# Convolution, bucketed attention, feed-forward and top-two expert layers over token groups

A Trainium2 kernel in raw Bass, and a series of changes to it. Each change is traced through the code, then its result is given.

Sixteen batch rows are processed in four groups of four. `schedule()` builds one list, `ORDER`, of head, stage and MoE entries: a group has eighteen head/stage slots and twenty MoE slots, MoE turn t holds slot t - 18g of group g, and up to two turns fit in a tick. Every compute engine walks the same `ORDER` and issues its own part of each entry, and semaphores counted per group, chunk or pair order the engines. Most SBUF buffers are rings of two indexed by `g % 2`, so groups 0 and 2 share storage, as do 1 and 3. On PE, `lend` records which semaphore count frees a shared PSUM bank and `take` waits for it, while the MoE products go to `H` and `Y` under their own waits.

## The inputs

The reference program's inputs, by name, type and shape:

~~~text
x: float32 [16, 256, 64]
L0_tok_w: float32 [5, 1, 64]
L0_tok_b: float32 [64]
L0_tok_gamma: float32 [64]
L0_tok_beta: float32 [64]
L0_tok_alpha: float32 [64]
L0_attn_rotations: float32 [1, 64, 4, 4]
L0_attn_norm1_g: float32 [64]
L0_attn_norm1_b: float32 [64]
L0_attn_q_w: float32 [64, 64]
L0_attn_kv_w: float32 [64, 128]
L0_attn_norm2_g: float32 [64]
L0_attn_norm2_b: float32 [64]
L0_attn_fc1_w: float32 [64, 256]
L0_attn_fc1_b: float32 [256]
L0_attn_fc2_w: float32 [256, 64]
L0_attn_fc2_b: float32 [64]
L0_ffn_Wr: float32 [64, 8]
L0_ffn_W1s: float32 [64, 256]
L0_ffn_b1s: float32 [256]
L0_ffn_W2s: float32 [256, 64]
L0_ffn_b2s: float32 [64]
L0_ffn_W1p: float32 [8, 64, 256]
L0_ffn_b1p: float32 [8, 256]
L0_ffn_W2p: float32 [8, 256, 64]
L0_ffn_b2p: float32 [8, 64]
~~~

## The kernel

This version passes the check below. Parts that the changes do not touch are left out, as marked.

~~~python
from contextlib import ExitStack
import numpy as np
import concourse.bass as bass
from concourse import mybir
F32 = mybir.dt.float32
F16 = mybir.dt.float16
U32 = mybir.dt.uint32
ALU = mybir.AluOpType
ACT = mybir.ActivationFunctionType
AX = mybir.AxisListType.X
P = 128
C = 64
E = 8
FF = 256
NB, T2 = 16, 256
T = T2 // 2
GN_EPS = 1e-3
LN_EPS = 1e-5
TAPS = 5
HASHES, BUCKETS, HEADS = 4, 8, 8
M = HASHES * BUCKETS
GB = 4
GROUPS = NB // GB
TOK = GB * T
PAIRS = E // 2
CHUNKS = 2 + 2 * E
STEPS = CHUNKS // 2
MASKED = float(2.0 ** 100)
TINY = 1e-30
FULL = 8192.0
STAGE_SLOTS = 18
STAGE_AT = (0, 10, 20, 30)
MOE_RATE = 2
STEP_SLOT = [2 * k + 3 for k in range(STEPS - 1)] + [CHUNKS]
Z_SLOT = [STEP_SLOT[2 + 2 * j] for j in range(PAIRS)]
MBC_SLOT = {4: (0, 1), 5: (2, 3)}
LAST = CHUNKS + 1
MOE_STRIDE = CHUNKS
def schedule():
    order, tick, turn = [], 0, 0
    turns = [[(g, turn - MOE_STRIDE * g) for g in range(GROUPS) if 0 <= turn - MOE_STRIDE * g <= LAST]
             for turn in range(MOE_STRIDE * (GROUPS - 1) + LAST + 1)]
    while turn < len(turns):
        stages = [(g, tick - STAGE_AT[g]) for g in range(GROUPS) if 0 <= tick - STAGE_AT[g] < STAGE_SLOTS]
        order += [("head", g, slot) for g, slot in stages]
        for k in range(MOE_RATE if stages or tick < STAGE_AT[-1] else 1):
            if turn < len(turns) and all(tick >= STAGE_AT[g] + STAGE_SLOTS for g, _ in turns[turn]):
                order += [("moe", g, slot) for g, slot in turns[turn]]
                turn += 1
            if k == 0:
                order += [("stage", g, slot) for g, slot in stages]
        tick += 1
    return order
ORDER = schedule()
def expert(n):
    return (n - 2) // 4 * 2 + (n - 2) % 2
def part(n):
    return (n - 2) // 2 % 2
def columns(sections):
    at, starts = 0, {}
    for name, width in sections:
        starts[name] = at
        at += width
    return starts, at
STEM, N_STEM = columns([("conv_w", TAPS * C), ("conv_b", C), ("gamma", C), ("beta", C), ("alpha", C), ("fc2_b", C)])
EARLY, N_EARLY = columns([
    ("b1p", 2 * E), ("b1s", 2), ("fc1_b", 2), ("b2p", PAIRS), ("b2s", 1), ("g1", 1), ("b1", 1), ("g2", 1), ("b2", 1),
    ("q", C), ("rot", 16), ("fc1", FF), ("wr", E), ("kv", 2 * C),
    ("ident", P), ("fold", C), ("hmask", HEADS), ("vmask", 2 * C), ("pri", BUCKETS), ("iota", E), ("sel", PAIRS * P),
    ("kcol", 1)])
LATE, N_LATE = columns([("w1s", FF), ("w1p", E * FF), ("fc2", 2 * C), ("w2s", 2 * C), ("w2p", E * 2 * C)])
def constants():
    p = np.arange(P)[:, None]
    hmask = np.zeros((P, HEADS), np.float32)
    hmask[:C] = p[:C] // 8 == np.arange(HEADS)
    hmask[C] = 1.0
    chan = np.arange(C)[None, :]
    kcol = np.zeros((P, 1), np.float32)
    kcol[C], kcol[C + 1] = MASKED, -MASKED
    return {
        "ident": np.eye(P),
        "fold": np.tile(np.eye(C), (2, 1)),
        "hmask": hmask,
        "vmask": np.concatenate([p // M + 4 * h == chan // 8 for h in range(2)], 1),
        "pri": np.tile(8.0 - np.arange(BUCKETS), (P, 1)),
        "iota": np.tile(np.arange(E), (P, 1)),
        "sel": np.concatenate([(p % 8 == 2 * j + np.arange(P)[None, :] // C) & (p < 16) for j in range(PAIRS)], 1),
        "kcol": kcol,
    }
def build(nc, xp, stem_d, early_d, late_d, out):
    (WQ, WROT, WFC1, WR, W1S, W1P), NW = (0, 64, 96, 352, 360, 616), 616 + E * FF
    SEGS = [(WQ, C), (WROT, 32), (WFC1, FF), (WR, E), (W1S, FF), (W1P, E * FF)]
    HEAD = 4
    ctx = ExitStack()
    with ctx:
        def sb(name, shape, dt=F32):
            return ctx.enter_context(nc.sbuf_tensor(name, shape, dt))
        def ring(name, shape, dt=F32):
            pair = [sb(f"{name}{k}", shape, dt) for k in range(2)]
            return lambda g: pair[g % 2]
        stem = sb("stem", [P, N_STEM])
        early = sb("early", [P, N_EARLY])
        late = sb("late", [P, N_LATE])
        ident16 = sb("ident16", [P, P], F16)
        sel16 = sb("sel16", [16, PAIRS, P], F16)
        ones_mean = sb("ones_mean", [P, P])
        ones_row = sb("ones_row", [1, P])
        nhalf = sb("nhalf", [P, 8])
        x_taps = sb("x_taps", [P, GROUPS, GB, TAPS * C])
        prod = sb("prod", [P, GB, TAPS * C])
        y_all = sb("y_all", [P, NB, C])
        wall = sb("wall", [P, WR])
        w_hi = sb("w_hi", [P, NW], F16)
        w_lo = sb("w_lo", [P, NW], F16)
        w_amax = sb("w_amax", [P, 6])
        w_max = sb("w_max", [P, 6])
        w_some = sb("w_some", [P, 6])
        w_pow = sb("w_pow", [P, 6])
        w_scale = sb("w_scale", [P, 6])
        w_inv = sb("w_inv", [P, 6])
        inv_q = sb("inv_q", [P, 1])
        inv_r = sb("inv_r", [P, 1])
        gb1 = sb("gb1", [C, C + 1])
        kaug = sb("kaug", [C + 2, C + 1])
        vaug = sb("vaug", [C + 2, C])
        bq = sb("bq", [C, 1])
        brot = sb("brot", [1, GB, HASHES, 2, 4])
        bfc1 = sb("bfc1", [P, 2])
        ysum = ring("ysum", [P, GB])
        yc = ring("yc", [P, GB, C])
        ysq = ring("ysq", [P, GB, C])
        sqs = ring("sqs", [P, GB])
        gve = ring("gve", [P, GB])
        grstd = ring("grstd", [P, GB])
        h1 = ring("h1", [P, GB, C])
        st = ring("st", [P, 3, GB, 6])
        mv = ring("mv", [P, 3, GB, 2])
        vv1 = ring("vv1", [P, 2, GB])
        rr1 = ring("rr1", [P, 2, GB])
        vv2 = ring("vv2", [P, GB])
        rr2 = ring("rr2", [P, GB])
        vv3 = ring("vv3", [P, GB])
        rr3 = ring("rr3", [P, GB])
        xhat = ring("xhat", [P, GB, C + 1])
        xa = ring("xa", [P, GB, C])
        xs1 = ring("xs1", [P, GB, 2, C], F16)
        xT1 = ring("xT1", [P, TOK], F16)
        qT = ring("qT", [C + 1, TOK])
        rmax = ring("rmax", [P, GB * HASHES])
        req = ring("req", [P, GB * HASHES, BUCKETS])
        rfirst = ring("rfirst", [P, GB * HASHES])
        oh = ring("oh", [P, GB, M])
        cnt = ring("cnt", [P, 1])
        rcnt = ring("rcnt", [P, 1])
        pooled = ring("pooled", [P, C + 2])
        pT = ring("pT", [C + 2, GB, 4, M])
        kbd = ring("kbd", [C + 1, GB, HEADS, M])
        vbd = ring("vbd", [P, GB, 2, P])
        smax = ring("smax", [P, GB * HEADS])
        sexp = ring("sexp", [P, GB * HEADS, M])
        eT = ring("eT", [P, GB * 2, P])
        rden = ring("rden", [P, GB, HEADS])
        r = ring("r", [P, GB, C])
        rb = ring("rb", [P, GB, C])
        yhat = ring("yhat", [P, GB, C])
        xs2 = ring("xs2", [P, GB, 2, C], F16)
        xT2 = ring("xT2", [P, TOK], F16)
        fg = ring("fg", [P, 2, TOK])
        h2 = ring("h2", [P, GB, C])
        xf = ring("xf", [P, GB, C])
        xs3 = ring("xs3", [P, GB, 2, C], F16)
        xT3 = ring("xT3", [P, TOK], F16)
        v8 = sb("v8", [P, GB, 8])
# ... lines 174 to 186 left out
        def bank(name, shape):
            return ctx.enter_context(nc.psum_tensor(name, shape, F32))
        H = bank("H", [P, 2, 512])
        Y = bank("Y", [P, 2, 512])
        S = bank("S", [P, 2, 512])
# ... lines 192 to 194 left out
        names = """
# ... lines 196 to 199 left out
            oh pool_ps pooled pt_ps pT kv_ps kvbd scores ssub sexp et_ps eT pv_ps r rb
            vv2 rr2 yhat yh yl xt2_ps xT2 fc1_ps fg fc2_ps h2 vv3 rr3 xf xh3 xl3 xt3_ps xT3
            moe_step router best th_in th ms maskt_ps maskT mbc_ps mbc
            mm1 gelu mm2 zsum_init z zadd folded ot stored0 stored1 stored2 stored3
        """.split()
        s = {n: ctx.enter_context(nc.semaphore(n)) for n in names}
        class Chain:
            def __init__(self, eng, sem):
                self.eng, self.sem, self.n = eng, sem, 0
            def link(self, ins):
                self.n += 1
                ins.then_inc(self.sem, 1)
                self.eng.wait_ge(self.sem, self.n)
        def bc(ap, axis, shape):
            return ap.unsqueeze(axis).to_broadcast(shape)
        def sec(name, n, rows=P):
            return early[0:rows, EARLY[name]:EARLY[name] + n]
        def stem_row(name):
            return bc(stem[:, STEM[name]:STEM[name] + C], 1, [P, GB, C])
        def seg_src(k):
            at, n = SEGS[k]
            if k < 3:
                return wall[:, at:at + n]
            return sec("wr", n) if k == 3 else late[:, LATE["w1s" if k == 4 else "w1p"]:][:, 0:n]
        def late_w(name, *dims):
            return late[:, LATE[name]:LATE[name] + int(np.prod(dims)) * C]
# ... lines 226 to 228 left out
        CW = stem[:, STEM["conv_w"]:STEM["conv_w"] + TAPS * C]
        stored = [s[f"stored{g}"] for g in range(GROUPS)]
        x_in = [s[f"x_in{g}"] for g in range(GROUPS)]
        XROW = xp.shape[1] * C
        block = ctx.enter_context(nc.Block())
        @block.sync
        def _(sp):
            for g in range(GROUPS):
                src = bass.AP(xp.tensor, g * GB * XROW, [[2 * C, P], [XROW, GB], [1, TAPS * C]])
                sp.dma_start(x_taps[:, g, :, :], src).then_inc(x_in[g], 16)
                if g == 0:
                    sp.dma_start(late[:, :], late_d).then_inc(s["late_in"], 16)
            for g in range(GROUPS):
                sp.wait_ge(s["ot"], g + 1)
                sp.dma_start(out[GB * g:GB * g + GB].rearrange("b t c -> t b c"), ot(g)[:, :, :]).then_inc(stored[g], 16)
            for g in range(GROUPS):
                sp.wait_ge(stored[g], 16)
        @block.gpsimd
        def _(pool):
# ... lines 248 to 253 left out
            def conv_piece(g, k):
# ... lines 255 to 263 left out
                elif k == 7:
                    chain.link(pool.tensor_tensor(prod[:, :, 0:64], prod[:, :, 0:64], prod[:, :, 256:320], ALU.add))
                else:
                    ins = pool.tensor_tensor(y_all[:, GB * g:GB * g + GB, :], prod[:, :, 0:64], stem_row("conv_b"), ALU.add)
                    ins.then_inc(s["conv_rest"], 1)
                    pool.wait_ge(s["conv_rest"], g)
            def rsqrt(ready, out_ap, in_ap, exponent, done, g):
                pool.wait_ge(s[ready], g + 1)
                pool.tensor_tensor(out_ap, in_ap, exponent, ALU.pow).then_inc(s[done], 1)
            def split_low(xs, full, high, done, g):
                pool.wait_ge(s[high], g + 1)
                pool.tensor_tensor(xs[:, :, 1, :], full, xs[:, :, 0, :], ALU.subtract).then_inc(s[done], 1)
            def moe(g, slot):
                for j in range(PAIRS):
                    if slot == Z_SLOT[j]:
                        if j == 0:
                            pool.wait_ge(s["zsum_init"], g + 1)
                        else:
                            pool.wait_ge(s["zadd"], PAIRS * g + j)
                        pool.wait_ge(s["z"], PAIRS * g + j + 1)
                        pool.tensor_tensor(zsum(g)[:, :], zsum(g)[:, :], zt[:, j % 2, :], ALU.add).then_inc(s["zadd"], 1)
            def stage(g, slot):
                if slot == 3:
                    rsqrt("gve", grstd(g)[:, :], gve(g)[:, :], nhalf[:, 0:GB], "grstd", g)
                elif slot == 4:
                    rsqrt("vv1", rr1(g)[:, :, :], vv1(g)[:, :, :], nhalf[:, :].rearrange("p (k b) -> p k b", k=2), "rr1", g)
                elif slot == 5:
                    split_low(xs1(g), xhat(g)[:, :, 0:C], "xh1", "xl1", g)
                elif slot == 6:
                    chain.link(pool.tensor_tensor(rb(g)[:, :, :], h1(g)[:, :, :], stem_row("fc2_b"), ALU.add))
                elif slot == 12:
                    rsqrt("vv2", rr2(g)[:, :], vv2(g)[:, :], nhalf[:, 0:GB], "rr2", g)
                elif slot == 13:
                    split_low(xs2(g), yhat(g)[:, :, :], "yh", "yl", g)
                elif slot == 14:
                    pool.tensor_tensor(rb(g)[:, :, :], rb(g)[:, :, :], r(g)[:, :, :], ALU.add).then_inc(s["rb"], 1)
                elif slot == 15:
                    rsqrt("vv3", rr3(g)[:, :], vv3(g)[:, :], nhalf[:, 0:GB], "rr3", g)
                elif slot == 16:
                    split_low(xs3(g), xf(g)[:, :, :], "xh3", "xl3", g)
            def maxima(lo, hi, ready, done):
                pool.wait_ge(s[ready], 1)
                pool.partition_all_reduce(w_max[:, lo:hi], w_amax[:, lo:hi], P, bass.bass_isa.ReduceOp.max).then_inc(s[done], 1)
            maxima(0, HEAD, "amax_head", "wmax_head")
            pieces = [(g, k) for g in range(1, GROUPS) for k in range(9)]
            for part_, g, slot in ORDER:
                if part_ == "head":
                    continue
                (moe if part_ == "moe" else stage)(g, slot)
                if part_ == "stage" and pieces:
                    conv_piece(*pieces.pop(0))
                    if g == 0 and slot < 3:
                        conv_piece(*pieces.pop(0))
                        conv_piece(*pieces.pop(0))
                if (part_, g, slot) == ("stage", 0, 8):
                    maxima(HEAD, 6, "amax_rest", "wmax_rest")
        @block.scalar
        def _(act):
            act.dma_start(stem[:, :], stem_d).then_inc(s["stem_in"], 16)
            act.dma_start(early[:, :], early_d).then_inc(s["early_in"], 16)
            def high_parts(lo, hi, scaled, done):
                act.wait_ge(s[scaled], 1)
                for k in range(lo, hi):
                    at, n = SEGS[k]
                    ins = act.activation(w_hi[:, at:at + n], seg_src(k), ACT.Copy, scale=w_scale[:, k:k + 1])
                ins.then_inc(s[done], 1)
            def copy(ready, out_ap, in_ap, done, g):
                act.wait_ge(s[ready], g + 1)
                act.activation(out_ap, in_ap, ACT.Copy).then_inc(s[done], 1)
            def moe(g, slot):
                if slot < CHUNKS:
                    n = CHUNKS * g + slot
                    act.wait_ge(s["mm1"], n + 1)
                    if n >= 4:
                        act.wait_ge(s["mm2"], (n - 4) // 2 + 1)
                    shared = slot < 2
                    col = EARLY["b1s"] + slot if shared else EARLY["b1p"] + 2 * expert(slot) + part(slot)
                    act.activation(g_ring[:, n % 4, :], H[:, n % 2, :], ACT.Gelu, bias=early[:, col:col + 1],
                                   scale=w_inv[:, 4:5] if shared else w_inv[:, 5:6]).then_inc(s["gelu"], 1)
                if slot == 1:
                    act.wait_ge(s["th_in"], g + 1)
                    act.activation(th[:, :], dlt[:, :], ACT.Tanh, scale=inv_r[:, 0:1]).then_inc(s["th"], 1)
                if slot == 3:
                    copy("maskt_ps", maskT[:, :], U16[0:16, 0:TOK], "maskT", g)
                for j in MBC_SLOT.get(slot, ()):
                    if g > 0:
                        act.wait_ge(s["z"], PAIRS * (g - 1) + j + 1)
                    act.wait_ge(s["mbc_ps"], PAIRS * g + j + 1)
                    act.activation(mbc[:, j, :], S[:, j % 2, :], ACT.Copy).then_inc(s["mbc"], 1)
                if slot == STEP_SLOT[0] + 1:
                    if g >= 2:
                        act.wait_ge(s["folded"], g - 1)
                    act.wait_ge(s["mm2"], STEPS * g + 1)
                    act.activation(zsum(g)[:, :], Y[:, 0, :], ACT.Identity, bias=sec("b2s", 1)).then_inc(s["zsum_init"], 1)
            def stage(g, slot):
                if slot == 1:
                    act.wait_ge(s["yc"], g + 1)
                    act.activation(ysq(g)[:, :, :], yc(g)[:, :, :], ACT.Square).then_inc(s["ysq"], 1)
                elif slot == 5:
                    copy("xhat", xs1(g)[:, :, 0, :], xhat(g)[:, :, 0:C], "xh1", g)
                elif slot == 8:
                    copy("pt_ps", pT(g)[:, :, :, :], Tb[0:C + 2, 0:P].rearrange("c (b m) -> c b m", b=GB).unsqueeze(2)
                         .to_broadcast([C + 2, GB, 4, M]), "pT", g)
                elif slot == 10:
                    act.wait_ge(s["ssub"], g + 1)
                    act.activation(sexp(g)[:, :, :], sexp(g)[:, :, :], ACT.Exp).then_inc(s["sexp"], 1)
                elif slot == 11:
                    copy("et_ps", eT(g)[:, :, :].rearrange("p a b -> p (a b)"), S[:, :, :].rearrange("p a b -> p (a b)"),
                         "eT", g)
                elif slot == 13:
                    copy("yhat", xs2(g)[:, :, 0, :], yhat(g)[:, :, :], "yh", g)
                elif slot == 16:
                    copy("xf", xs3(g)[:, :, 0, :], xf(g)[:, :, :], "xh3", g)
            def head(g, slot):
                if slot == 6:
                    copy("xt1_ps", xT1(g)[:, :], U16[:, 0:TOK], "xT1", g)
                elif slot == 7:
                    act.wait_ge(s["q_ps"], g + 1)
                    act.activation(qT(g)[0:C, :], S[0:C, 0, :], ACT.Identity, bias=bq[:, 0:1],
                                   scale=inv_q[0:C, 0:1]).then_inc(s["qT"], 1)
                elif slot == 14:
                    copy("xt2_ps", xT2(g)[:, :], U16[:, 0:TOK], "xT2", g)
                elif slot == 15:
                    for c in range(2):
                        act.wait_ge(s["fc1_ps"], 2 * g + c + 1)
                        act.activation(fg(g)[:, c, :], S[:, c, :], ACT.Gelu, bias=bfc1[:, c:c + 1],
                                       scale=w_inv[:, 2:3]).then_inc(s["fg"], 1)
                elif slot == 17:
                    if g >= 2:
                        act.wait_ge(s["mm1"], CHUNKS * (g - 1))
                    copy("xt3_ps", xT3(g)[:, :], U16[:, 0:TOK], "xT3", g)
            for part_, g, slot in ORDER:
                {"head": head, "stage": stage, "moe": moe}[part_](g, slot)
                if (part_, g, slot) == ("stage", 0, 1):
                    high_parts(0, HEAD, "scale_head", "hi_head")
                if (part_, g, slot) == ("stage", 0, 8):
                    high_parts(HEAD, 6, "scale_rest", "hi_rest")
        @block.vector
        def _(dve):
            prep = Chain(dve, s["prep_step"])
            chain = Chain(dve, s["stage_step"])
            mchain = Chain(dve, s["moe_step"])
            def maxima(lo, hi, done):
                for k in range(lo, hi):
                    ins = dve.tensor_reduce(w_amax[:, k:k + 1], seg_src(k), AX, ALU.max, apply_absolute_value=True)
                ins.then_inc(s[done], 1)
            def scales(lo, hi, ready, done):
                dve.wait_ge(s[ready], 1)
                prep.link(dve.tensor_scalar(w_some[:, lo:hi], w_max[:, lo:hi], TINY, None, ALU.max))
                prep.link(dve.tensor_scalar(w_pow[:, lo:hi].bitcast(U32), w_some[:, lo:hi].bitcast(U32), 0x7F800000, None,
                                            ALU.bitwise_and))
                prep.link(dve.tensor_scalar(w_inv[:, lo:hi], w_pow[:, lo:hi], 1.0 / FULL, None, ALU.mult))
                dve.reciprocal(w_scale[:, lo:hi], w_inv[:, lo:hi]).then_inc(s[done], 1)
                dve.wait_ge(s[done], 1)
            def low_parts(lo, hi, high, done):
                dve.wait_ge(s[high], 1)
                for k in range(lo, hi):
                    at, n = SEGS[k]
                    ins = dve.scalar_tensor_tensor(w_lo[:, at:at + n], seg_src(k), w_scale[:, k:k + 1],
                                                   w_hi[:, at:at + n], ALU.mult, ALU.subtract)
                ins.then_inc(s[done], 1)
            def conv_first():
                q = sexp(0)[:, :, :].rearrange("p a m -> p (a m)")
                q = q[:, 0:GB * TAPS * C - GB * C].rearrange("p (b n) -> p b n", b=GB)
                taps = x_taps[:, 0, :, :]
                y = y_all[:, 0:GB, :]
                dve.wait_ge(s["stem_in"], 16)
                dve.wait_ge(x_in[0], 16)
                dve.tensor_tensor(y, taps[:, :, 256:320], bc(CW[:, 256:320], 1, [P, GB, C]), ALU.mult)
                prep.link(dve.tensor_tensor(q, taps[:, :, 0:256], bc(CW[:, 0:256], 1, [P, GB, 4 * C]), ALU.mult))
                dve.tensor_tensor(q[:, :, 0:128], q[:, :, 0:128], q[:, :, 128:256], ALU.add)
                prep.link(dve.tensor_tensor(y, y, stem_row("conv_b"), ALU.add))
                prep.link(dve.tensor_tensor(q[:, :, 0:64], q[:, :, 0:64], q[:, :, 64:128], ALU.add))
                dve.tensor_tensor(y, y, q[:, :, 0:64], ALU.add).then_inc(s["conv0"], 1)
                dve.wait_ge(s["conv0"], 1)
            def stats(k, src, g):
                for b in range(GB):
                    ins = dve.bn_stats(st(g)[:, k, b, :], src[:, b, :])
                chain.link(ins)
                for b in range(GB):
                    ins = dve.bn_aggr(mv(g)[:, k, b, :], st(g)[:, k, b, :])
                chain.link(ins)
            def normalise(k, dst, src, rstd, g):
                for b in range(GB):
                    ins = dve.tensor_scalar(dst[:, b, 0:C], src[:, b, :], mv(g)[:, k, b, 0:1], rstd[:, b:b + 1],
                                            ALU.subtract, ALU.mult)
                return ins
            def moe(g, slot):
                if slot == 0:
                    dve.wait_ge(s["router"], g + 1)
                    for b in range(GB):
                        ins = dve.max(v8[:, b, :], Tb[:, E * b:E * b + E])
                    mchain.link(ins)
                    dve.tensor_tensor(dlt[:, :], v8[:, :, 1], v8[:, :, 0], ALU.subtract).then_inc(s["th_in"], 1)
                    for b in range(GB):
                        ins = dve.max_index(i8[:, b, :], v8[:, b, :], Tb[:, E * b:E * b + E])
                    ins.then_inc(s["best"], 1)
                    dve.wait_ge(s["best"], g + 1)
                    mchain.link(dve.tensor_tensor(
                        oh2[:, :, :, :], sec("iota", E).unsqueeze(1).unsqueeze(1).to_broadcast([P, GB, 2, E]),
                        i8[:, :, 0:2].unsqueeze(3).to_broadcast([P, GB, 2, E]), ALU.is_equal))
                elif slot == 2:
                    dve.wait_ge(s["th"], g + 1)
                    dve.tensor_scalar(tw[:, :, 0], th[:, :], -0.5, 0.5, ALU.mult, ALU.add)
                    mchain.link(dve.tensor_scalar(tw[:, :, 1], th[:, :], 0.5, 0.5, ALU.mult, ALU.add))
                    mchain.link(dve.tensor_tensor(oh2[:, :, :, :], oh2[:, :, :, :],
                                                  tw[:, :, :].unsqueeze(3).to_broadcast([P, GB, 2, E]), ALU.mult))
                    mchain.link(dve.tensor_tensor(mask[:, :, :], oh2[:, :, 0, :], oh2[:, :, 1, :], ALU.add))
                    mchain.link(dve.tensor_copy(ms[:, :, 0, :], mask[:, :, :]))
                    dve.tensor_tensor(ms[:, :, 1, :], mask[:, :, :], ms[:, :, 0, :], ALU.subtract).then_inc(s["ms"], 1)
                for j in range(PAIRS):
                    if slot == Z_SLOT[j]:
                        dve.wait_ge(s["mm2"], STEPS * g + 3 + 2 * j)
                        dve.wait_ge(s["mbc"], PAIRS * g + j + 1)
                        if PAIRS * g + j >= 2:
                            dve.wait_ge(s["zadd"], PAIRS * g + j - 1)
                        dve.scalar_tensor_tensor(zt[:, j % 2, :], Y[:, (j + 1) % 2, :],
                                                 early[:, EARLY["b2p"] + j:EARLY["b2p"] + j + 1],
                                                 mbc[:, j, :], ALU.add, ALU.mult).then_inc(s["z"], 1)
                if slot == LAST:
                    dve.wait_ge(s["folded"], g + 1)
                    if g >= 2:
                        dve.wait_ge(stored[g - 2], 16)
                    dve.tensor_tensor(ot(g)[:, :, :], Y[:, 1, 0:GB * C].rearrange("p (b c) -> p b c", b=GB), h2(g)[:, :, :],
                                      ALU.add).then_inc(s["ot"], 1)
            def stage(g, slot):
                y = y_all[:, GB * g:GB * g + GB, :]
                hashed = [P, GB * HASHES, BUCKETS]
                if slot == 0:
                    if g > 0:
                        dve.wait_ge(s["conv_rest"], g)
                    if g >= 2:
                        dve.wait_ge(s["xT3"], g - 1)
                    dve.tensor_reduce(ysum(g)[:, :], y, AX, ALU.add).then_inc(s["ysum"], 1)
                elif slot == 2:
                    dve.wait_ge(s["ysq"], g + 1)
                    dve.tensor_reduce(sqs(g)[:, :], ysq(g)[:, :, :], AX, ALU.add).then_inc(s["sqs"], 1)
                elif slot == 4:
                    dve.wait_ge(s["grstd"], g + 1)
                    for b in range(GB):
                        ins = dve.scalar_tensor_tensor(yc(g)[:, b, :], yc(g)[:, b, :], grstd(g)[:, b:b + 1],
                                                       stem[:, STEM["gamma"]:STEM["gamma"] + C], ALU.mult, ALU.mult)
                    chain.link(ins)
                    chain.link(dve.tensor_tensor(yc(g)[:, :, :], yc(g)[:, :, :], stem_row("beta"), ALU.add))
                    chain.link(dve.scalar_tensor_tensor(ysq(g)[:, :, :], yc(g)[:, :, :], 0.0, stem_row("alpha"),
                                                        ALU.min, ALU.mult))
                    chain.link(dve.scalar_tensor_tensor(h1(g)[:, :, :], yc(g)[:, :, :], 0.0, ysq(g)[:, :, :],
                                                        ALU.max, ALU.add))
                    stats(0, h1(g), g)
                    dve.tensor_scalar(vv1(g)[:, 0, :], mv(g)[:, 0, :, 1], LN_EPS, None, ALU.add)
                    dve.tensor_scalar(vv1(g)[:, 1, :], mv(g)[:, 0, :, 1], 1.0 + LN_EPS, LN_EPS ** 2, ALU.mult,
                                      ALU.add).then_inc(s["vv1"], 1)
                elif slot == 5:
                    dve.wait_ge(s["rr1"], g + 1)
                    normalise(0, xhat(g), h1(g), rr1(g)[:, 1, :], g).then_inc(s["xhat"], 1)
                    normalise(0, xa(g), h1(g), rr1(g)[:, 0, :], g)
                elif slot == 6:
                    dve.wait_ge(s["rot_ps"], g + 1)
# ... lines 522 to 574 left out
                elif slot == 16:
                    dve.wait_ge(s["rr3"], g + 1)
                    normalise(2, xf(g), h2(g), rr3(g), g).then_inc(s["xf"], 1)
            def head(g, slot):
                if slot == 1:
                    dve.wait_ge(s["mean"], g + 1)
                    dve.tensor_tensor(yc(g)[:, :, :], y_all[:, GB * g:GB * g + GB, :], bc(Ub[:, 0:GB], 2, [P, GB, C]),
                                      ALU.subtract).then_inc(s["yc"], 1)
                elif slot == 3:
                    dve.wait_ge(s["var"], g + 1)
                    dve.tensor_scalar(gve(g)[:, :], Tb[:, 0:GB], GN_EPS, None, ALU.add).then_inc(s["gve"], 1)
# ... lines 586 to 595 left out
            maxima(0, HEAD, "amax_head")
            for part_, g, slot in ORDER:
                {"head": head, "stage": stage, "moe": moe}[part_](g, slot)
                if (part_, g) != ("stage", 0):
                    continue
                if slot == 0:
# ... lines 602 to 632 left out
        def _(pe):
            ident = sec("ident", P)
            held = {}
            def take(*banks):
                for b in banks:
                    if b in held:
                        pe.wait_ge(*held[b])
            def lend(b, sem, value):
                held[b] = (s[sem], value)
            def split_product(out_ap, at, n, rhs):
                pe.matmul(out_ap, w_hi[:, at:at + n], rhs, start=True, stop=False)
                return pe.matmul(out_ap, w_lo[:, at:at + n], rhs, start=False, stop=True)
            def transposes(xs, low, done, g):
                take("U")
                pe.wait_ge(s[low], g + 1)
                for b in range(GB):
                    ins = pe.transpose(U16[:, P * b:P * b + P], xs[:, b, :, :].rearrange("p k c -> p (k c)"), ident16[:, :])
                ins.then_inc(s[done], 1)
            def moe(g, slot):
                if slot == 0:
                    take("T")
# ... lines 654 to 660 left out
                if slot < CHUNKS:
                    n = CHUNKS * g + slot
                    if n >= 2:
                        pe.wait_ge(s["gelu"], n - 1)
                    at = W1S + P * slot if slot < 2 else W1P + FF * expert(slot) + P * part(slot)
                    split_product(H[:, n % 2, :], at, P, xT3(g)[:, :]).then_inc(s["mm1"], 1)
                for k in range(STEPS):
                    if slot == STEP_SLOT[k]:
                        j = (k - 1) // 2
                        bank_ = 0 if k == 0 else (j + 1) % 2
                        opens = k == 0 or k % 2 == 1
                        if k == 0 and g > 0:
                            pe.wait_ge(s["z"], PAIRS * g)
                        elif k == 1 and g > 0:
                            pe.wait_ge(s["ot"], g)
                        elif k == 3:
                            pe.wait_ge(s["zsum_init"], g + 1)
                        elif k > 3 and opens:
                            pe.wait_ge(s["z"], PAIRS * g + j - 1)
                        pe.wait_ge(s["gelu"], CHUNKS * g + 2 * k + 2)
                        for half in range(2):
                            n = 2 * k + half
                            w = w2s[:, half, :] if k == 0 else w2p[:, expert(n), part(n), :]
                            ins = pe.matmul(Y[C * half:C * half + C, bank_, :], w, g_ring[:, (CHUNKS * g + n) % 4, :],
                                            start=opens, stop=(k == 0 or not opens), skip_group_check=True)
# ... lines 686 to 698 left out
                if slot == LAST:
# ... lines 700 to 703 left out
                    ins.then_inc(s["folded"], 1)
            def stage(g, slot):
                if slot == 0:
                    take("U")
# ... lines 708 to 799 left out
                elif slot == 16:
                    transposes(xs3(g), "xl3", "xt3_ps", g)
                    lend("U", "xT3", g + 1)
            misc = Y[:, 0, :]
# ... lines 804 to 812 left out
            pe.wait_ge(s["static"], 1)
            for part_, g, slot in ORDER:
                if (part_, g, slot) == ("stage", 0, 5):
                    pe.wait_ge(s["consts16"], 1)
                    pe.wait_ge(s["misc"], 1)
                    pe.wait_ge(s["lo_head"], 1)
                if (part_, g, slot) == ("moe", 0, 0):
                    pe.wait_ge(s["lo_rest"], 1)
                    pe.wait_ge(s["late_in"], 16)
                if part_ != "head":
                    (moe if part_ == "moe" else stage)(g, slot)
def lay_out(a):
    def both(w):
        return np.tile(w.reshape(C, -1), (2, 1))
    def everywhere(v):
        return np.tile(v.reshape(1, -1), (P, 1))
    def by_feature(w):
        return w.reshape(-1, P, C).transpose(1, 0, 2).reshape(P, -1)
# ... lines 831 to 847 left out
def kernel(**inputs):
# ... lines 849 to 853 left out
    for name in ("xp", "stem", "early", "late"):
        arrays[f"in_{name}_dram"] = laid[name]
        aps.append(nc.dram_tensor(f"in_{name}_dram", laid[name].shape, F32, kind="ExternalInput").ap())
    out = nc.dram_tensor("out_0_dram", (NB, T, C), F32, kind="ExternalOutput").ap()
# ... lines 858 to 861 left out
~~~

## The check

Each version is built for the chip and then run in the instruction-level simulator with its race detector on. The run must end, and the outputs must be finite and agree with the reference within bounds. A version can fail by a data race (a PSUM bank conflict among them), a semaphore race, a deadlock, NaN or inf, wrong values, a read of memory that it has not written, or a refusal by the build. The simulator fills memory that was never written with NaN and refuses most reads of bytes that still belong to an earlier tile.

## Change 1, to the kernel above

~~~diff
--- before.py
+++ after.py
@@ -29,7 +29,7 @@
 TINY = 1e-30
 FULL = 8192.0
 STAGE_SLOTS = 18
-STAGE_AT = (0, 10, 20, 30)
+STAGE_AT = (0, 20, 80, 100)
 MOE_RATE = 2
 STEP_SLOT = [2 * k + 3 for k in range(STEPS - 1)] + [CHUNKS]
 Z_SLOT = [STEP_SLOT[2 + 2 * j] for j in range(PAIRS)]
@@ -44,7 +44,7 @@
         stages = [(g, tick - STAGE_AT[g]) for g in range(GROUPS) if 0 <= tick - STAGE_AT[g] < STAGE_SLOTS]
         order += [("head", g, slot) for g, slot in stages]
         for k in range(MOE_RATE if stages or tick < STAGE_AT[-1] else 1):
-            if turn < len(turns) and all(tick >= STAGE_AT[g] + STAGE_SLOTS for g, _ in turns[turn]):
+            if turn < len(turns) and (tick >= 40 and all(tick >= STAGE_AT[g] + STAGE_SLOTS for g, _ in turns[turn])):
                 order += [("moe", g, slot) for g, slot in turns[turn]]
                 turn += 1
             if k == 0:
~~~

The change moves the later group starts in `STAGE_AT` to ticks 20, 80 and 100 and holds every MoE turn in `schedule()` until tick 40. Two things are to be checked: whether all of group 0's `mm1` matmuls precede group 2's `xT3` copy in `ORDER`, and whether every bank the MoE turns take is released by an entry its reader can reach.

`act.wait_ge(s["mm1"], CHUNKS * (g - 1))` asks for 18 at group 2 and 36 at group 3. Group 1's stages end at tick 37 and two turns fit in each tick, so turns 0 to 35 fill ticks 40 to 57. Head entry (2, 17) is at tick 97 and (3, 17) at tick 117. All 36 `mm1` increments of groups 0 and 1 stand before both, and MoE waits name no counts from later entries.

The MoE readers use `Tb` at slot 0, `U16` at slot 3 and `S` at slots 4 and 5; the rest read `H` and `Y`. For groups 0 and 1 those slots fall in ticks 40 to 51, where no stage is active. Group 2's slots 0 to 3 fall in ticks 98 and 99, after its last stage at 97. Its slots 4 and 5 surround (stage, 3, 0) at tick 100, whose `take("U")` is released by the `maskT` copy of tick 99; ACT copies `S` within those two turns. Group 3's turns start at tick 118, after its last stage. Each release precedes its taker in `ORDER`.

Verdict: it passes the check.

Result: the version passed the check.

## Change 2, on top of change 1

~~~diff
--- before.py
+++ after.py
@@ -29,7 +29,7 @@
 TINY = 1e-30
 FULL = 8192.0
 STAGE_SLOTS = 18
-STAGE_AT = (0, 20, 80, 100)
+STAGE_AT = (0, 20, 40, 60)
 MOE_RATE = 2
 STEP_SLOT = [2 * k + 3 for k in range(STEPS - 1)] + [CHUNKS]
 Z_SLOT = [STEP_SLOT[2 + 2 * j] for j in range(PAIRS)]
@@ -44,7 +44,7 @@
         stages = [(g, tick - STAGE_AT[g]) for g in range(GROUPS) if 0 <= tick - STAGE_AT[g] < STAGE_SLOTS]
         order += [("head", g, slot) for g, slot in stages]
         for k in range(MOE_RATE if stages or tick < STAGE_AT[-1] else 1):
-            if turn < len(turns) and (tick >= 40 and all(tick >= STAGE_AT[g] + STAGE_SLOTS for g, _ in turns[turn])):
+            if turn < len(turns) and tick >= 80:
                 order += [("moe", g, slot) for g, slot in turns[turn]]
                 turn += 1
             if k == 0:
~~~

The change starts the groups' stages twenty ticks apart and replaces the per-group readiness test for MoE turns with the single condition `tick >= 80`. Two things are to be checked: whether the `mm1` count awaited before the slot-17 `xT3` copy is reachable from work placed earlier in `ORDER`, and whether `h2(g)` keeps its contents until the `ot` addition at slot `LAST` reads it.

On PE, stage (2, 16) at tick 56 writes `U16` and runs `lend("U", "xT3", g + 1)`, which records count 3. The copy that raises `xT3` to 3 is ACT's head (2, 17) at tick 57, behind `act.wait_ge(s["mm1"], CHUNKS * (g - 1))`, which is 18. Turn 0 is not placed before tick 80, and with one turn per tick the eighteenth `mm1` belongs to tick 97.

So ACT stops at tick 57 with `mm1` at 0 and `xT3` at 2. PE walks on to stage (3, 0) at tick 60, where `if slot == 0:` does `take("U")` and waits for `xT3` 3. PE needs ACT's copy, and ACT needs PE's turns, which lie behind that take. DVE then parks in head (3, 1) on `mean` 4.

`h2(0)` and `h2(2)` are one ring buffer. Stage (2, 16) reads `h2(2)` at tick 56, while group 0's `ot` addition is turn 19 at tick 99, so group 2's rows would be added. This second fault is never met, because DVE stops at tick 61.

Verdict: it deadlocks.

Result: the version deadlocked.

~~~text
DeadlockException: Deadlock detected!
simulate(): machine quiescent with 21 timeline(s) still parked — deadlock:
  core 0 I-1069: parked on SemWait { wait: SyncWait { sync_type: semaphore, id: 129, ant_name: Some("mean"), wait_mode: sem_ge_imm, wait_value: Some(4), wait_reg: None }, receive_overhead_ns: 7 }
  core 0 I-1071: parked on DeviceAcquire { device: Engine { engine: DVE, component: WAIT_STAGE }, role: OTHER, parts: DeviceParts { mask: 65535, mode: 0 } }
  core 0 I-1073: parked on DeviceAcquire { device: Engine { engine: DVE, component: WAIT_STAGE }, role: OTHER, parts: DeviceParts { mask: 65535, mode: 0 } }
  core 0 I-1075: parked on DeviceAcquire { device: Engine { engine: DVE, component: WAIT_STAGE }, role: OTHER, parts: DeviceParts { mask: 65535, mode: 0 } }
[cut]
~~~

## Change 3, on top of change 1

~~~diff
--- before.py
+++ after.py
@@ -44,7 +44,7 @@
         stages = [(g, tick - STAGE_AT[g]) for g in range(GROUPS) if 0 <= tick - STAGE_AT[g] < STAGE_SLOTS]
         order += [("head", g, slot) for g, slot in stages]
         for k in range(MOE_RATE if stages or tick < STAGE_AT[-1] else 1):
-            if turn < len(turns) and (tick >= 40 and all(tick >= STAGE_AT[g] + STAGE_SLOTS for g, _ in turns[turn])):
+            if turn < len(turns) and all(tick >= STAGE_AT[g] + STAGE_SLOTS for g, _ in turns[turn]):
                 order += [("moe", g, slot) for g, slot in turns[turn]]
                 turn += 1
             if k == 0:
~~~

The change drops the `tick >= 40` condition, so a MoE turn is placed as soon as its groups have finished their stages. Two things are to be checked: whether group 0's turns and group 1's stages hand over banks `U`, `S` and `T` without a circular wait, and whether group 0's unfinished `Y` and `zsum` contents survive the gap before turn 18.

Group 0's stages end at tick 17, so turns 0 to 3 run at ticks 18 and 19 with no stage active. Turns 4 to 17 surround group 1's slots 0 to 6 at ticks 20 to 26. DVE reads `Tb` in turn 0, ACT reads `U16` in turn 3 and `S` in turns 4 and 5; later slots read no banks but `H` and `Y`. At stage (1, 0) PE's `take("U")` needs the `maskT` copy of tick 19. ACT has no work in that stage entry between turns 4 and 5. The banks pass from group 0's turns to group 1's stages, and no wait points forward.

Turn 17 at tick 26 opens step 7 in `Y[:, 0, :]`; step 8 closes it in turn 18 at tick 38. In the version it starts from, group 1's same sum stays open from turn 35 at tick 57 to turn 36 at tick 98, across all eighteen stage slots of group 2, so stage work keeps off that bank. The next write of that bank, group 1's step 0, waits for `z` 4. `zsum(0)` shares storage only with `zsum(2)`, whose first write waits for `folded` 1.

Verdict: it passes the check.

Result: the version passed the check.

## Change 4, to the kernel above

~~~diff
--- before.py
+++ after.py
@@ -29,7 +29,7 @@
 TINY = 1e-30
 FULL = 8192.0
 STAGE_SLOTS = 18
-STAGE_AT = (0, 10, 20, 30)
+STAGE_AT = (0, 20, 40, 60)
 MOE_RATE = 2
 STEP_SLOT = [2 * k + 3 for k in range(STEPS - 1)] + [CHUNKS]
 Z_SLOT = [STEP_SLOT[2 + 2 * j] for j in range(PAIRS)]
~~~

The change spaces the four groups' stages twenty ticks apart and leaves the readiness test for MoE turns as it was. Two things are to be checked: whether the `mm1` count awaited before each later `xT3` copy comes from turns already placed in `ORDER`, and whether MoE slots that use `U` or `S` in a stage's tick find those banks released by reachable entries.

ACT's slot-17 copy waits for `mm1` 18 at group 2 and 36 at group 3. Group 0 is ready at tick 18, so turns 0 to 17 take ticks 18 to 26. Turn 18 needs group 1 at tick 38, and turns 18 to 35 take ticks 38 to 46. The copies are at ticks 57 and 77, so both counts come from turns already placed.

MoE readers use `Tb` at slot 0, `U16` at slot 3 and `S` at slots 4 and 5. Slots 0 to 3 of groups 0, 1 and 2 fall in ticks 18–19, 38–39 and 58–59, between one group's last stage and the next group's first, so `U` is not used by MoE in a stage's tick. Slots 4 and 5 fall in ticks 20, 40 and 60, around the next group's slot 0. The stage readers of `S` placed before those slots all belong to groups finished at least three ticks earlier, and ACT's slot-4 copies precede slot 5. The `take("U")` of that stage 0 is freed by `maskT` one tick earlier. Group 3's turns start at tick 78, after its last stage at 77.

Verdict: it passes the check.

Result: the version passed the check.

## Change 5, to the kernel above

~~~diff
--- before.py
+++ after.py
@@ -44,7 +44,7 @@
         stages = [(g, tick - STAGE_AT[g]) for g in range(GROUPS) if 0 <= tick - STAGE_AT[g] < STAGE_SLOTS]
         order += [("head", g, slot) for g, slot in stages]
         for k in range(MOE_RATE if stages or tick < STAGE_AT[-1] else 1):
-            if turn < len(turns) and all(tick >= STAGE_AT[g] + STAGE_SLOTS for g, _ in turns[turn]):
+            if turn < len(turns) and (tick >= 40 and all(tick >= STAGE_AT[g] + STAGE_SLOTS for g, _ in turns[turn])):
                 order += [("moe", g, slot) for g, slot in turns[turn]]
                 turn += 1
             if k == 0:
~~~

The change keeps the stage starts and adds a condition that no MoE turn is placed before tick 40. Two things are to be checked: whether group 2's wait on `mm1` ahead of its `xT3` copy can be met by entries the scalar engine and PE reach first, and whether `h2(0)` is read for `ot` before group 2 writes the same ring buffer.

Group 2 starts at tick 20, so ACT meets head (2, 17) at tick 37 and executes `act.wait_ge(s["mm1"], CHUNKS * (g - 1))`, which is 18. Turn 0 is now placed at tick 40, so `mm1` is 0 there. ACT issues nothing further, and `xT3` stays at 2.

PE has lent `U` in stage (2, 16) at tick 36 with `lend("U", "xT3", g + 1)`, count 3. Any later `take("U")` parks PE on `xT3` 3, which only ACT's blocked copy raises. Apart from that take, PE could issue `mm1` for n = 0 and 1 at most: at n = 2, `pe.wait_ge(s["gelu"], n - 1)` needs a GELU from ACT's turn 0, which lies behind tick 37. So 18 is out of reach, and PE and ACT wait for each other.

`h2(0)` and `h2(2)` are one buffer. `normalise(2, xf(g), h2(g), rr3(g), g)` reads group 2's values there at tick 36, while group 0's `ot` addition is turn 19 at tick 51. That second fault would corrupt the output, but the deadlock stops the engines before that addition.

Verdict: it deadlocks.

Result: the version deadlocked.

~~~text
DeadlockException: Deadlock detected!
simulate(): machine quiescent with 19 timeline(s) still parked — deadlock:
  core 0 I-1118: parked on SemWait { wait: SyncWait { sync_type: semaphore, id: 147, ant_name: Some("pool_ps"), wait_mode: sem_ge_imm, wait_value: Some(4), wait_reg: None }, receive_overhead_ns: 7 }
  core 0 I-1120: parked on DeviceAcquire { device: Engine { engine: DVE, component: WAIT_STAGE }, role: OTHER, parts: DeviceParts { mask: 65535, mode: 0 } }
  core 0 I-1122: parked on DeviceAcquire { device: Engine { engine: DVE, component: WAIT_STAGE }, role: OTHER, parts: DeviceParts { mask: 65535, mode: 0 } }
  core 0 I-1124: parked on DeviceAcquire { device: Engine { engine: DVE, component: WAIT_STAGE }, role: OTHER, parts: DeviceParts { mask: 65535, mode: 0 } }
[cut]
~~~

## Change 6, to the kernel above

~~~diff
--- before.py
+++ after.py
@@ -388,12 +388,14 @@
                         act.wait_ge(s["fc1_ps"], 2 * g + c + 1)
                         act.activation(fg(g)[:, c, :], S[:, c, :], ACT.Gelu, bias=bfc1[:, c:c + 1],
                                        scale=w_inv[:, 2:3]).then_inc(s["fg"], 1)
+                elif slot == 16:
+                    copy("xf", xs3(g)[:, :, 0, :], xf(g)[:, :, :], "xh3", g)
                 elif slot == 17:
                     if g >= 2:
                         act.wait_ge(s["mm1"], CHUNKS * (g - 1))
                     copy("xt3_ps", xT3(g)[:, :], U16[:, 0:TOK], "xT3", g)
             for part_, g, slot in ORDER:
-                {"head": head, "stage": stage, "moe": moe}[part_](g, slot)
+                (moe if part_ == "moe" else stage)(g, slot)
                 if (part_, g, slot) == ("stage", 0, 1):
                     high_parts(0, HEAD, "scale_head", "hi_head")
                 if (part_, g, slot) == ("stage", 0, 8):
~~~

The change adds a slot-16 `xh3` copy to the scalar engine's `head` function and makes that engine call `stage` for both the head and stage entries of `ORDER`. Two things are to be checked: whether `xT1`, `qT`, `xT2`, `fg` and `xT3` still reach the counts their waiters need, and whether each activation in `stage` runs once per group.

On ACT, `xT1`, `qT`, `xT2`, `fg` and `xT3` are incremented only inside `head`. The new dispatch `(moe if part_ == "moe" else stage)(g, slot)` never calls `head`, so all five counts stay at 0 and the added slot-16 branch is never entered. DVE's slot 0 needs `xT3` 1 at group 2 and would wait for ever. That fault lies later: the first of these copies belongs to slot 6.

`ORDER` holds both ("head", 0, 1) and ("stage", 0, 1) in tick 1, with no turn between them. Each now calls `stage(0, 1)`, so `ACT.Square` from `yc(0)` into `ysq(0)` is issued twice. Both wait for `yc` 1, which one DVE increment satisfies for both, and neither waits on `ysq`. The Trainium skill's ScalarE page says back-to-back ACTIVATEs overlap, so queue order does not finish the first write before the second starts. The race detector finds two unordered writes of `ysq(0)`. The values are equal, but group 0 now raises `ysq` to 2, which already meets group 1's `dve.wait_ge(s["ysq"], g + 1)`; the missing `head` counts would still hang a chip.

Verdict: it fails with a data race.

Result: the version failed with a data race.

~~~text
RaceCondition: Single-core race (core 0)
WRITE(ysq0) without proper synchronization with prior op WRITE(ysq0) which is Activation instruction #3, but this WRITE is only synchronized with Activation instructions through #0.
Prior Instruction I-279 : ACT Activation wait:S[yc]>=1 out=[dt.float32@ysq0_set:[[256, 128], [1, 256]]] in=[dt.float32@yc0_set:[[256, 128], [1, 256]], 0, 1, 0] func=ActivationFunctionType.Square  update:S[ysq]++1
Current Instruction I-281 : ACT Activation wait:S[yc]>=1 out=[dt.float32@ysq0_set:[[256, 128], [1, 256]]] in=[dt.float32@yc0_set:[[256, 128], [1, 256]], 0, 1, 0] func=ActivationFunctionType.Square  update:S[ysq]++1
~~~
